# Causal masking of the row-maximum pass in the attention: moved from the tensor engine to the vector engine's reduction

A Trainium2 kernel in raw Bass, reviewed for correctness before it was run.

## The reference

~~~python
import numpy as np
import jax
import jax.numpy as jnp
def _softmax(x, axis=-1):
    return jax.nn.softmax(x, axis=axis)
def _gelu(x):
    return jax.nn.gelu(x, approximate=True)
def _silu(x):
    return jax.nn.silu(x)
def _sigmoid(x):
    return jax.nn.sigmoid(x)
def _layernorm(x, axis=-1, eps=1e-05):
    m = jnp.mean(x, axis=axis, keepdims=True)
    v = jnp.var(x, axis=axis, keepdims=True)
    return (x - m) / jnp.sqrt(v + eps)
def _scatter_add(tgt, idx, src, axis=0):
    return tgt.at[idx].add(src)
def _segment_sum(src, seg, n):
    return jax.ops.segment_sum(src, seg, n)
kernel_name = 'mk_macaron_d1_jaxref_r8_b58ce0'
def setup_inputs(seed: int=0):
    np.random.seed(seed)
    _w = jnp.asarray
    def _L0_attn_setup():
        import jax, jax.numpy as jnp
        import numpy as np
        D_MODEL, N_HEADS, N_KV, HEAD_DIM, D_LAT = (128, 8, 2, 128, 32)
        N_REP = N_HEADS // N_KV
        B, T = (2, 256)
        key = jax.random.key(seed)
        ks = jax.random.split(key, 8)
        s = lambda fan_in: 1.0 / np.sqrt(fan_in)
        return {'x': jax.random.normal(ks[0], (B, T, D_MODEL), jnp.float32), 'wq': jax.random.normal(ks[1], (D_MODEL, N_HEADS * HEAD_DIM), jnp.float32) * s(D_MODEL), 'wk_down': jax.random.normal(ks[2], (D_MODEL, N_KV * D_LAT), jnp.float32) * s(D_MODEL), 'wv_down': jax.random.normal(ks[3], (D_MODEL, N_KV * D_LAT), jnp.float32) * s(D_MODEL), 'wk_up': jax.random.normal(ks[4], (D_LAT, HEAD_DIM), jnp.float32) * s(D_LAT), 'wv_up': jax.random.normal(ks[5], (D_LAT, HEAD_DIM), jnp.float32) * s(D_LAT), 'wo': jax.random.normal(ks[6], (N_HEADS * HEAD_DIM, D_MODEL), jnp.float32) * s(N_HEADS * HEAD_DIM)}
    _L0_attn_in = _L0_attn_setup()
    def _L0_ffn_setup():
        import jax, jax.numpy as jnp
        import numpy as np
        TOP_K = 2
        EPS = 1e-10
        key = jax.random.key(seed)
        k1, k2, k3, k4 = jax.random.split(key, 4)
        B, S, H, E = (4, 256, 128, 8)
        tokens = jax.random.normal(k1, (B, S, H), dtype=jnp.float32)
        router_w = jax.random.normal(k2, (E, H), dtype=jnp.float32) * (1.0 / np.sqrt(H))
        router_b = jax.random.normal(k3, (E,), dtype=jnp.float32) * 0.01
        expert_weights = jax.random.normal(k4, (E, H, H), dtype=jnp.float32) * (1.0 / np.sqrt(H))
        return {'tokens': tokens, 'router_w': router_w, 'router_b': router_b, 'expert_weights': expert_weights}
    _L0_ffn_in = _L0_ffn_setup()
    _d = {'L0_attn_x': _L0_attn_in['x'], 'L0_attn_wq': _L0_attn_in['wq'], 'L0_attn_wk_down': _L0_attn_in['wk_down'], 'L0_attn_wv_down': _L0_attn_in['wv_down'], 'L0_attn_wk_up': _L0_attn_in['wk_up'], 'L0_attn_wv_up': _L0_attn_in['wv_up'], 'L0_attn_wo': _L0_attn_in['wo'], 'L0_ffn_router_w': _L0_ffn_in['router_w'], 'L0_ffn_router_b': _L0_ffn_in['router_b'], 'L0_ffn_expert_weights': _L0_ffn_in['expert_weights']}
    _x0 = _d['L0_attn_x']
    _d['L0_attn_x'] = jax.random.normal(jax.random.fold_in(jax.random.key(seed), 1), (4, 1024, 128), dtype=_x0.dtype)
    del _x0
    return _d
def reference(L0_attn_x, L0_attn_wq, L0_attn_wk_down, L0_attn_wv_down, L0_attn_wk_up, L0_attn_wv_up, L0_attn_wo, L0_ffn_router_w, L0_ffn_router_b, L0_ffn_expert_weights):
    def _L0_attn_ref(x, wq, wk_down, wv_down, wk_up, wv_up, wo):
        import jax, jax.numpy as jnp
        import numpy as np
        D_MODEL, N_HEADS, N_KV, HEAD_DIM, D_LAT = (128, 8, 2, 128, 32)
        N_REP = N_HEADS // N_KV
        B, T = (2, 256)
        Bq, Tq, _ = x.shape
        scale = HEAD_DIM ** (-0.5)
        q = (x @ wq).reshape(Bq, Tq, N_KV, N_REP, HEAD_DIM)
        k_lat = (x @ wk_down).reshape(Bq, Tq, N_KV, D_LAT)
        v_lat = (x @ wv_down).reshape(Bq, Tq, N_KV, D_LAT)
        k = jnp.einsum('bkhl,ld->bkhd', k_lat, wk_up)
        v = jnp.einsum('bkhl,ld->bkhd', v_lat, wv_up)
        scores = jnp.einsum('bqhrd,bkhd->bhrqk', q, k) * scale
        causal = jnp.tril(jnp.ones((Tq, Tq), dtype=bool))
        scores = jnp.where(causal, scores, jnp.finfo(scores.dtype).min)
        probs = jax.nn.softmax(scores, axis=-1)
        y = jnp.einsum('bhrqk,bkhd->bqhrd', probs, v)
        y = y.reshape(Bq, Tq, N_HEADS * HEAD_DIM)
        return y @ wo
    def _L0_ffn_ref(tokens, router_w, router_b, expert_weights):
        import jax, jax.numpy as jnp
        import numpy as np
        TOP_K = 2
        EPS = 1e-10
        B, S, H = tokens.shape
        E = expert_weights.shape[0]
        logits = jnp.einsum('bsh,eh->bse', tokens, router_w) + router_b
        probs = jax.nn.softmax(logits, axis=-1)
        top_p, top_i = jax.lax.top_k(probs, TOP_K)
        w = top_p / (jnp.sum(top_p, axis=-1, keepdims=True) + EPS)
        x = tokens.reshape(-1, H)
        idx = top_i.reshape(-1, TOP_K)
        wf = w.reshape(-1, TOP_K)
        y_all = jnp.einsum('nh,ehd->ned', x, expert_weights)
        y_k = jnp.take_along_axis(y_all, idx[:, :, None], axis=1)
        out = jnp.einsum('nk,nkh->nh', wf, y_k)
        acc = jnp.clip(jnp.sum(wf, axis=-1), EPS, None)
        out = (out / acc[:, None]).reshape(B, S, H)
        scale = 1.0 + jnp.sum(w, axis=-1, keepdims=True) * EPS
        return out * scale
    x = L0_attn_x
    x = x + 0.5 * _L0_ffn_ref(_layernorm(x, axis=-1), L0_ffn_router_w, L0_ffn_router_b, L0_ffn_expert_weights)
    x = x + _L0_attn_ref(_layernorm(x, axis=-1), L0_attn_wq, L0_attn_wk_down, L0_attn_wv_down, L0_attn_wk_up, L0_attn_wv_up, L0_attn_wo)
    x = x + 0.5 * _L0_ffn_ref(_layernorm(x, axis=-1), L0_ffn_router_w, L0_ffn_router_b, L0_ffn_expert_weights)
    return x
_drawn_inputs = setup_inputs
def setup_inputs(seed=0):
    import zlib
    import numpy as np
    out = dict(_drawn_inputs(seed))
    spreads = {}
    factors = {}
    for name, (base, spread) in spreads.items():
        noise = np.random.default_rng([zlib.crc32(name.encode()), seed]).standard_normal(out[name].shape)
        drawn = base * np.exp(spread * noise) if base else spread * noise
        out[name] = jnp.asarray(drawn.astype(out[name].dtype))
    for name, factor in factors.items():
        out[name] = (out[name] * factor).astype(out[name].dtype)
    return out
~~~

## The kernel before

This version passed the check below.

Parts that the change does not touch are left out, as marked.

~~~python
from collections import defaultdict, namedtuple
from contextlib import ExitStack
import concourse.bass as bass
from concourse import mybir
F32 = mybir.dt.float32
F32R = mybir.dt.float32r
BF16 = mybir.dt.bfloat16
FP16 = mybir.dt.float16
ALU = mybir.AluOpType
ACT = mybir.ActivationFunctionType
AX = mybir.AxisListType
NB, T, D = 4, 1024, 128
P = 128
NT = T // P
CH = 512
NC = T // CH
TC = CH // P
NN = NB * NC
NE = 8
NH, NKV, DL = 8, 2, 32
NR = NH // NKV
SCALE = float(D) ** -0.5
LN_EPS = 1e-5
EPS = 1e-10
MASKED = -1e30
MROW = 3 * DL
KROWS = MROW + 2
MUNIT = 64.0
TINY = 1e-30
QUADS = [(c, g) for c in range(NC) for g in range(NKV)]
NQ = len(QUADS)
QTILES = [TC * (c + 1) for c, g in QUADS]
QSTART = [NR * sum(QTILES[:q]) for q in range(NQ)]
NS = NR * sum(QTILES)
NG = sum(QTILES)
GSTART = [sum(QTILES[:q]) for q in range(NQ)]
NALL = NB * NS
NMX, NST, NFB = 2, 2, 2
MX, ST, OB, DB, FB = 0, 2, 4, 5, 6
NPG = 4
PV_LAG = 3
HALF = NE // 2
STAT_STEPS = 7
GATE_STEPS = 27
N_DMA = 16
CONST_STEPS = 9
Pace = namedtuple("Pace", "bn stats stat_slots power xn xt xt_step logits route route_slots y "
                          "bn_1 stats_1 power_1 xn_1 xt_1 key query query_step value")
QUICK = Pace(bn=0, stats=1, stat_slots=2, power=3, xn=4, xt=7, xt_step=0, logits=10, route=11, route_slots=4, y=16,
             bn_1=4, stats_1=14, power_1=16, xn_1=17, xt_1=20, key=23, query=24, query_step=1, value=27)
WIDE = Pace(bn=0, stats=3, stat_slots=2, power=6, xn=9, xt=14, xt_step=2, logits=20, route=23, route_slots=6, y=33,
            bn_1=4, stats_1=14, power_1=17, xn_1=19, xt_1=22, key=26, query=27, query_step=2, value=31)
PER_TILE = 3
Unit = namedtuple("Unit", "f index n count start pace")
FRONT = [Unit(0, 0, 0, 1, -70, QUICK), Unit(0, 1, 1, 1, -46, QUICK)] \
    + [Unit(0, b + 1, b * NC, NC, (b - 1) * NS - 11, WIDE) for b in range(1, NB)]
BACK = [Unit(1, b, b * NC, NC, (b + 1) * NS + (48 if b < NB - 2 else 14), WIDE) for b in range(NB - 1)] \
    + [Unit(1, NB - 1, NN - 2, 1, NALL - NS + 60, QUICK), Unit(1, NB, NN - 1, 1, NALL + 11, QUICK)]
UNITS = sorted(FRONT + BACK, key=lambda u: u.start + u.pace.y)
UNIT = {(u.f, u.n + i): u for u in UNITS for i in range(u.count)}
TILES = [(u.f, u.n + i, t) for u in UNITS for i in range(u.count) for t in range(TC)]
TILE = {k: i for i, k in enumerate(TILES)}
LO, HI = -72, NALL + 48
# ... lines 64 to 69 left out
PLAN = defaultdict(list)
for _u in UNITS:
# ... lines 72 to 77 left out
    for _i in range(_u.count):
# ... lines 79 to 86 left out
        for _t in range(TC):
            _y = tile_slot(_u.f, _n, _t)
            PLAN["y", _y].append((_u.f, _n, 2 * _t))
            PLAN["y", _y + 1].append((_u.f, _n, 2 * _t + 1))
            PLAN["scale", _y + 1].append((_u.f, _n, _t))
            PLAN["combine", _y + 2].append((_u.f, _n, _t))
            PLAN["finish", _y + 3].append((_u.f, _n, _t))
# ... lines 94 to 133 left out
GROUPS = [(b, q, j) for b in range(NB) for q in range(NQ) for j in range(QTILES[q])]
GROUP = {g: i for i, g in enumerate(GROUPS)}
# ... lines 136 to 144 left out
MAXIMA = [(b, q) + m for b in range(NB) for q in range(NQ) for m in max_blocks(q)]
# ... lines 146 to 153 left out
MAX_AT = {}
for _m in range(NALL):
    MAX_AT.setdefault(max_slot(_m), []).append(_m)
def quad_maxima(Q):
    b, q = divmod(Q, NQ)
    return b * NS + QSTART[q] + NR * QTILES[q]
def row_slot(Q):
    return max_slot(quad_maxima(Q) - 1) + 2
ROW_AT, END_AT, PV_AT = {}, {}, {}
# ... lines 163 to 167 left out
MX_USES, FB_HOME = [], {}
NOBODY = (None, LO)
FB_HELD = {FB + _i: NOBODY for _i in range(NFB)}
FB_EXTRA = {ST + _i: NOBODY for _i in range(NST)}
def take_home(s, use, until):
    held = {**FB_HELD, **FB_EXTRA} if s < -4 or s > NALL + 2 else FB_HELD
    home = min(sorted(held), key=lambda k: held[k][1])
    assert held[home][1] <= s, (use, held, s)
    FB_HOME[use] = home, held[home][0]
    (FB_HELD if home in FB_HELD else FB_EXTRA)[home] = use, until
for _s in range(LO, HI):
    if _s == 0:
        SCORES_AFTER = [FB_EXTRA[ST + _i][0] for _i in range(NST)]
        FB_EXTRA = {ST + _i: (("scores", NALL), NALL) for _i in range(NST)}
    if _s in ROW_AT:
        MX_USES.append(("row", ROW_AT[_s]))
    MX_USES += [("block", m) for m in MAX_AT.get(_s, [])]
    for _n, _t in PLAN["join", _s]:
        if _t == 0:
# ... lines 187 to 189 left out
    for _n in PLAN["key", _s]:
        take_home(_s, ("k", _n), _s + 1)
    for _n, _g in PLAN["query", _s]:
        take_home(_s, ("q", _n, _g), _s + 1)
    for _n in PLAN["value", _s]:
        take_home(_s, ("v", _n), _s + 1)
    for _l, _n in PLAN["xt", _s]:
        take_home(_s, ("xt", _l, _n), _s + 2)
    for _f, _n in PLAN["logits", _s]:
        _u = UNIT[_f, _n]
        if _n == _u.n:
            take_home(_s, ("logits", _f, _n), _u.start + _u.pace.route + _u.pace.route_slots - 1)
    for _f, _n, _j in PLAN["y", _s]:
        take_home(_s, ("y", _f, _n, _j), _s + 1)
MX_USE = {u: i for i, u in enumerate(MX_USES)}
def need(engine, semaphore, value):
    if value > 0:
        engine.wait_ge(semaphore, value)
def macaron(nc, x, wq, wk_down, wv_down, wk_up, wv_up, wo, router_w, router_b, experts, out):
    ctx = ExitStack()
    with ctx:
        def sb(name, shape, dt=F32):
            return ctx.enter_context(nc.sbuf_tensor(name, shape, dt))
        def sem(name):
            return ctx.enter_context(nc.semaphore(name))
        def sems(name, n):
            return [sem(f"{name}{i}") for i in range(n)]
        bank = [ctx.enter_context(nc.psum_tensor(f"bank{i}", [P, CH], F32)) for i in range(8)]
        ident = sb("ident", [P, P])
        ident_b = sb("ident_b", [P, P], BF16)
        mask_qk = sb("mask_qk", [P, P], BF16)
        mask_kq = sb("mask_kq", [P, P], BF16)
        ones = sb("ones", [P, DL])
        ones_row = sb("ones_row", [2, P])
        rank = sb("rank", [P, NE])
        half_power = sb("half_power", [P, NT])
        rb_sb = sb("rb_sb", [P, NE])
        upT = sb("upT", [P, 2 * DL])
        aq_hi = sb("aq_hi", [P, NH * DL], F32R)
        aq_lo = sb("aq_lo", [P, NH * DL], F32R)
        down_hi = sb("down_hi", [P, 2 * NKV * DL], F32R)
        down_lo = sb("down_lo", [P, 2 * NKV * DL], F32R)
        we_hi = sb("we_hi", [P, NE * D], F32R)
        we_lo = sb("we_lo", [P, NE * D], F32R)
        rw_parts = sb("rw_parts", [P, 2 * NE], F32R)
        wo_lat = sb("wo_lat", [P, NKV, D])
        peak = sb("peak", [P, 2])
        peaks = sb("peaks", [2, 4])
        unit = sb("unit", [P, 2])
        per_unit = sb("per_unit", [P, 2])
        exp_scale = sb("exp_scale", [P, 1])
        x0 = sb("x0", [P, NC, TC, D])
        x1 = sb("x1", [P, 2, NT, D])
        x2 = sb("x2", [P, 2 * NC, TC, D])
        prob = sb("prob", [P, NPG, NR, CH])
        den_t = sb("den_t", [P, CH])
        r_t = sb("r_t", [P, CH])
        wq_sb, wo_sb = (x2[:, i * NC:(i + 1) * NC].rearrange("p c t d -> p (c t) d") for i in range(2))
        wqT = x1[:, 1]
        wk_up_sb, wv_up_sb, rw_sb = den_t[0:DL, 0:D], den_t[0:DL, D:2 * D], den_t[0:NE, 2 * D:3 * D]
        down_sb = r_t[:, 0:2 * NKV * DL]
# ... lines 251 to 257 left out
        xn = sb("xn", [P, 4, TC, D])
        xT_hi = sb("xT_hi", [P, 4, CH], F32R)
        xT_lo = sb("xT_lo", [P, 4, CH], F32R)
        g_l = sb("g_l", [P, NT, NE])
        g_s = sb("g_s", [P, NT, NE])
# ... lines 263 to 268 left out
        pair_sum = sb("pair_sum", [P, 2, 2, D])
        q_hi = sb("q_hi", [P, 2, NKV, CH], FP16)
        q_lo = sb("q_lo", [P, 2, NKV, CH], FP16)
        k_hi = sb("k_hi", [NKV * DL, 2, CH], FP16)
        k_lo = sb("k_lo", [NKV * DL, 2, CH], FP16)
        q_stack = sb("q_stack", [KROWS, NC, NH, CH], FP16)
        k_stack = sb("k_stack", [KROWS, 2, NKV, T], FP16)
        v_lat = sb("v_lat", [P, 2, NT, NKV, DL])
        m_part = sb("m_part", [P, 2, 2, NR, TC])
        m_fin = sb("m_fin", [P, 2, NR, TC])
        mT_hi = sb("mT_hi", [NR * TC, 2, P], FP16)
        mT_lo = sb("mT_lo", [NR * TC, 2, P], FP16)
        rec = sb("rec", [P, CH // DL])
        o_sb = sb("o_sb", [P, CH])
        yT = sb("yT", [P, NKV, T])
        small_loaded = sem("small_loaded")
# ... lines 285 to 336 left out
        STACK_DMAS = 3 * (NR + 1)
# ... lines 338 to 350 left out
        def route_bank(u):
# ... lines 352 to 356 left out
            return home[:, 0:nt * 2 * NE].rearrange("p (t e) -> p t e", t=nt), part, small
        def mx_bank(use):
            return bank[MX + MX_USE[use] % NMX]
        def fb_bank(use):
# ... lines 361 to 372 left out
        def _(sp):
# ... lines 374 to 387 left out
            def stack_keys(n, g):
# ... lines 389 to 392 left out
                for i, part in enumerate((k_hi, k_hi, k_lo)):
                    sp.dma_start(k_stack[i * DL:(i + 1) * DL, b % 2, g, cols(c)],
                                 part[rows, n % 2, :]).then_inc(stacked[c * NKV + g], N_DMA)
            def stack_queries(n, g, r):
                b, c = divmod(n, NC)
                q = c * NKV + g
                sp.wait_ge(qlo_ready, n * NKV + g + 1)
                need(sp, st_done, (b - 1) * NS + QSTART[q] + NR * QTILES[q])
                rows = slice(r * DL, (r + 1) * DL)
                for i, part in enumerate((q_hi, q_lo, q_hi)):
                    sp.dma_start(q_stack[i * DL:(i + 1) * DL, c, g * NR + r, :],
                                 part[rows, n % 2, g, :]).then_inc(stacked[q], N_DMA)
            def stack_maxima(Q):
                c, g = QUADS[Q % NQ]
                sp.wait_ge(mlo_ready, Q + 1)
                for i, part in enumerate((mT_hi, mT_lo)):
                    sp.dma_start(q_stack[MROW + i:MROW + i + 1, c, g * NR:(g + 1) * NR, :],
                                 part[:, Q % 2, :]).then_inc(m_row[Q % NQ], N_DMA)
            for s in range(LO, HI):
                if s in ROW_AT:
                    stack_maxima(ROW_AT[s])
                for n, g in PLAN["stack_keys", s]:
                    stack_keys(n, g)
                for n, g, r in PLAN["stack_queries", s]:
                    if n or r < NR // 2:
                        stack_queries(n, g, r)
                for n in PLAN["load", s]:
                    if n + 2 < NN:
                        sp.wait_ge(dve_picked, (TILE[0, n, TC - 1] + 1) * HALF)
                        load(n + 2)
                for n in PLAN["store", s]:
                    sp.wait_ge(tile_done, TILE[1, n, TC - 1] + 1)
                    sp.dma_start(tokens(out, n), x2[:, n % 4]).then_inc(stored[n % 4], N_DMA)
            for i in range(4):
                sp.wait_ge(stored[i], NN // 4 * N_DMA)
        @block.gpsimd
        def _(pool):
            steps = [0]
            def step(ins):
                ins.then_inc(const_step, 1)
                steps[0] += 1
                pool.wait_ge(const_step, steps[0])
            def select(out, base, pattern, cm, op=ALU.not_equal, fill=1.0):
                step(nc.gpsimd.affine_select(out=out, in_=out, compare_op=op, fill=fill, base=base,
                                             pattern=pattern, channel_multiplier=cm))
            step(nc.gpsimd.memset(ident[:], 0.0))
            select(ident[:], 0, [[-1, P]], 1)
            step(nc.gpsimd.memset(half_power[:], -0.5))
            step(nc.gpsimd.memset(ident_b[:], 0.0))
            select(ident_b[:], 0, [[-1, P]], 1)
            step(nc.gpsimd.memset(mask_qk[:], 0.0))
            select(mask_qk[:], 0, [[-1, P]], 1, ALU.is_ge, MASKED)
            step(nc.gpsimd.memset(mask_kq[:], 0.0))
            select(mask_kq[:], 0, [[1, P]], -1, ALU.is_ge, MASKED)
            assert steps[0] == CONST_STEPS
            def norm_power(l, n, chunks):
                at, run = norm_tiles(l, n, chunks), runs(l, n)
                pool.wait_ge(stat_step[l], run * STAT_STEPS)
                nc.gpsimd.tensor_tensor(rstd[:, l, at], var_eps[:, l, at], half_power[:, 0:chunks * TC], ALU.pow)\
                    .then_inc(rstd_step[l], 1)
                pool.wait_ge(rstd_step[l], run * 2 - 1)
                nc.gpsimd.tensor_tensor(shift[:, l, at], neg_mean[:, l, at], rstd[:, l, at], ALU.mult)\
                    .then_inc(rstd_step[l], 1)
            def finish_tile(f, n, t):
                tile = TILE[f, n, t]
                if t == 0 and f == 0:
                    need(pool, x2_ready, n - 3)
                pair = pair_sum[:, tile % 2]
                pool.wait_ge(act_picked, (tile + 1) * HALF)
                pool.wait_ge(dve_picked, (tile + 1) * HALF)
                nc.gpsimd.tensor_tensor(pair, dve_sum[:, tile % 2, 1:3], scaled[:, tile % 2, 2:4], ALU.add)\
                    .then_inc(pair_step, 1)
                pool.wait_ge(pair_step, 2 * tile + 1)
                nc.gpsimd.tensor_tensor(pair[:, 0], pair[:, 0], pair[:, 1], ALU.add).then_inc(pair_step, 1)
                pool.wait_ge(pair_step, 2 * tile + 2)
                nc.gpsimd.tensor_tensor(x_out(f, n)[:, t, :], pair[:, 0], dve_sum[:, tile % 2, 0], ALU.add)\
                    .then_inc(tile_done, 1)
            def normalise(Q):
                b, q = divmod(Q, NQ)
                c, g = QUADS[q]
                pool.wait_ge(o_copied, Q + 1)
                pool.wait_ge(den_step, 3 * Q + 3)
                need(pool, attn_done, b * NC + c - 1)
                nc.gpsimd.tensor_tensor(yT[:, g, cols(c)], o_sb[:], r_t[:], ALU.mult).then_inc(y_ready, 1)
            for s in range(LO, HI):
# ... lines 478 to 483 left out
                for f, n, t in PLAN["finish", s]:
                    finish_tile(f, n, t)
        @block.scalar
        def _(act):
            def copy(dst, src, scale=1.0):
                return nc.scalar.activation(dst, src, ACT.Copy, scale=scale)
            def prepare_small():
                act.wait_ge(prep_pe, 1)
# ... lines 492 to 508 left out
            def standardise(l, n, half):
# ... lines 510 to 515 left out
                for t in range(2 * half, 2 * half + 2):
                    at = n * TC + t
                    nc.scalar.activation(xn[:, xt_home(l, n), t, :], x_in(l, n)[:, t, :], ACT.Identity,
                                         bias=shift[:, l, at:at + 1],
                                         scale=rstd[:, l, at:at + 1]).then_inc(xn_ready[l], 1)
            def high_part(l, n):
                if l == 0:
# ... lines 523 to 532 left out
            def scale_tile(f, n, t):
# ... lines 534 to 538 left out
                for i in range(HALF):
                    nc.scalar.activation(scaled[:, tile % 2, i, :],
                                         fb_bank(("y", f, n, 2 * t))[:, i * D:(i + 1) * D], ACT.Copy,
                                         scale=gate_of(f, n, t)[:, i:i + 1]).then_inc(act_picked, 1)
            def keys(n):
                b, c = divmod(n, NC)
# ... lines 545 to 567 left out
            def exponent(n):
# ... lines 569 to 575 left out
                nc.scalar.activation(into, bank[ST + n % NST][:, 0:w], ACT.Exp,
                                     scale=exp_scale[:, 0:1]).then_inc(p_ready, 1)
            def maxima_high(Q):
                act.wait_ge(mT_psum, Q + 1)
                need(act, m_row[(Q - 2) % NQ], ((Q - 2) // NQ + 1) * 2 * N_DMA)
                copy(mT_hi[:, Q % 2, :], mx_bank(("row", Q))[0:NR * TC, 0:P], 1.0 / MUNIT).then_inc(mhi_ready, 1)
            def output(Q):
                b, q = divmod(Q, NQ)
# ... lines 584 to 615 left out
        def _(dve):
            V = nc.vector
# ... lines 618 to 620 left out
            V.memset(ones_row[:], 1.0).then_inc(set_up, 1)
            V.memset(k_stack[MROW:KROWS, :, :, :], -MUNIT).then_inc(set_up, 1)
            def low(dst, src, hi):
                return V.tensor_tensor(dst, src, hi.bitcast(F32), ALU.subtract)
            def scaled_low(dst, src, scale, hi):
                return V.scalar_tensor_tensor(out=dst, in0=src, scalar=scale, in1=hi, op0=ALU.mult, op1=ALU.subtract)
            def prepare_small():
# ... lines 628 to 636 left out
            def prepare_rest():
                dve.wait_ge(prep_act, 7)
                V.tensor_reduce(out=peak[:, 0:1], in_=bank[OB][:, 0:NH * DL], op=ALU.max, axis=AX.X,
                                apply_absolute_value=True).then_inc(peak_step, 1)
                V.tensor_reduce(out=peak[:, 1:2], in_=down_sb[:, 0:NKV * DL], op=ALU.max, axis=AX.X,
                                apply_absolute_value=True).then_inc(peak_step, 1)
                low(aq_lo[:], bank[OB][:, 0:NH * DL], aq_hi[:]).then_inc(prep_dve, 1)
            def prepare_units():
                dve.wait_ge(peak_pe, 1)
                V.reduce_max(peaks[:, 0:1], bank[MX][0:2, 0:P], AX.X).then_inc(peak_step, 1)
                dve.wait_ge(peak_step, 3)
                V.tensor_scalar(peaks[:, 2:4], ident[0:2, 0:2], peaks[:, 0:1], TINY, ALU.mult, ALU.max)\
# ... lines 649 to 680 left out
            def routing(u, lo, hi):
# ... lines 682 to 698 left out
                step(0, None, V.tensor_tensor, s_l, logits[:, :, 0:NE], bias_b, ALU.add)
                step(1, 0, V.tensor_tensor, p_l, logits[:, :, NE:2 * NE], s_l, ALU.add)
                step(2, 1, V.reduce_max, r0, p_l, AX.X)
                step(3, 2, V.tensor_tensor, s_s, p_l, per_expert(r0), ALU.subtract)
                step(4, 2, V.tensor_tensor, p_s, p_l, per_expert(r0), ALU.subtract)
                step(5, 4, V.scalar_tensor_tensor, out=p_k, in0=p_s, scalar=0.0, in1=rank_b,
                     op0=ALU.is_ge, op1=ALU.mult)
                step(6, 5, V.reduce_max, r1, p_k, AX.X)
                step(7, 6, V.tensor_tensor, s_1, p_k, per_expert(r1), ALU.is_equal)
                step(8, 7, V.scalar_tensor_tensor, out=p_2, in0=s_1, scalar=-3e38, in1=p_s,
                     op0=ALU.mult, op1=ALU.add)
                step(9, 8, V.reduce_max, r2, p_2, AX.X)
                step(10, 8, V.reduce_sum, r4, s_e, AX.X)
                step(11, 9, V.tensor_tensor, p_k, p_2, per_expert(r2), ALU.is_ge)
                step(12, 11, V.tensor_tensor, p_k, p_k, rank_b, ALU.mult)
                step(13, 12, V.reduce_max, r1, p_k, AX.X)
                step(14, 13, V.tensor_tensor, p_2, p_k, per_expert(r1), ALU.is_equal)
                step(15, 14, V.tensor_tensor, p_l, p_2, s_1, ALU.add)
                step(16, 15, V.tensor_tensor, s_l, p_l, s_e, ALU.mult)
                step(17, 16, V.reduce_sum, p_5, s_l, AX.X)
                step(18, 17, V.scalar_tensor_tensor, out=r4, in0=r4, scalar=EPS, in1=p_5,
                     op0=ALU.mult, op1=ALU.add)
                step(19, 18, V.reciprocal, r4, r4)
                step(20, 19, V.tensor_tensor, p_5, p_5, r4, ALU.mult)
                step(21, 20, V.tensor_scalar, r6, p_5, EPS, 2.0, ALU.max, ALU.mult)
                step(22, 20, V.tensor_scalar, p_7, p_5, EPS, 1.0, ALU.mult, ALU.add)
                step(23, 21, V.reciprocal, r6, r6)
                step(24, 22, V.tensor_tensor, p_7, p_7, r4, ALU.mult)
# ... lines 727 to 731 left out
            def combine(f, n, t):
# ... lines 733 to 735 left out
                need(dve, tile_done, tile - 1)
                dve.wait_ge(y_done, 2 * tile + 2)
                sums = [dve_sum[:, tile % 2, i, :] for i in range(3)]
                addends = [x_in(2 * f, n)[:, t, :], scaled[:, tile % 2, 0, :], scaled[:, tile % 2, 1, :], sums[0]]
                for e in range(HALF):
                    if e == 1:
                        dve.wait_ge(act_picked, tile * HALF + 2)
                    if e == HALF - 1:
                        dve.wait_ge(dve_picked, tile * HALF + 1)
                    V.scalar_tensor_tensor(out=sums[e % 3], in0=fb_bank(("y", f, n, 2 * t + 1))[:, e * D:(e + 1) * D],
                                           scalar=gate_of(f, n, t)[:, HALF + e:HALF + e + 1], in1=addends[e],
                                           op0=ALU.mult, op1=ALU.add).then_inc(dve_picked, 1)
            def chains(s, part):
                for u, i in PLAN["route", s]:
                    k, parts = i * 3 + part, u.pace.route_slots * 3
                    routing(u, GATE_STEPS * k // parts, GATE_STEPS * (k + 1) // parts)
                for i in range(2):
                    k, parts = i * 3 + part, 6
                    lo, hi = STAT_STEPS * k // parts, STAT_STEPS * (k + 1) // parts
                    for u in PLAN["stats", s - i]:
                        statistics(2 * u.f, u.n, u.count, lo, hi)
                    for n in PLAN["stats_1", s - i]:
                        statistics(1, n, 1, lo, hi)
            def reduce(m):
                b, q, i, r, k, w = MAXIMA[m]
                Q, c = b * NQ + q, QUADS[q][0]
                into = (m_part[:, Q % 2, k // CH] if c else m_fin[:, Q % 2])[:, r, i % TC:i % TC + 1]
                if m == quad_maxima(Q) - NR * QTILES[q]:
                    need(dve, mT_psum, Q - 1)
                dve.wait_ge(mx_done, m + 1)
                V.reduce_max(into, mx_bank(("block", m))[:, 0:w], AX.X).then_inc(mx_red, 1)
            def merge(Q):
                dve.wait_ge(mx_red, quad_maxima(Q))
                V.tensor_tensor(m_fin[:, Q % 2], m_part[:, Q % 2, 0], m_part[:, Q % 2, 1], ALU.max)\
                    .then_inc(m_merged, 1)
            def maxima_low(Q):
                dve.wait_ge(mhi_ready, Q + 1)
                scaled_low(mT_lo[:, Q % 2, :], mx_bank(("row", Q))[0:NR * TC, 0:P], 1.0 / MUNIT, mT_hi[:, Q % 2, :])\
                    .then_inc(mlo_ready, 1)
            def denominators(Q, step):
                if step == 0:
                    b, q = divmod(Q, NQ)
                    dve.wait_ge(pv_done, GROUP[b, q, QTILES[q] - 1] + 1)
                    V.transpose(den_t[:], bank[DB][:]).then_inc(den_step, 1)
                elif step == 1:
                    dve.wait_ge(den_step, 3 * Q + 1)
                    V.reciprocal(rec[:], den_t[:, 0:CH:DL]).then_inc(den_step, 1)
                else:
                    dve.wait_ge(den_step, 3 * Q + 2)
                    need(dve, y_ready, Q)
                    V.transpose(r_t[:].rearrange("p (n l) -> p n l", l=DL),
                                rec[:].unsqueeze(2).to_broadcast([P, CH // DL, DL])).then_inc(den_step, 1)
            def join(n):
                dve.wait_ge(attn_done, n + 1)
                need(dve, stored[n % 4], n // 4 * N_DMA)
                V.tensor_tensor(x_in(2, n), fb_bank(("join", n))[:].rearrange("p (t d) -> p t d", t=TC), x_in(1, n),
                                ALU.add).then_inc(x2_ready, 1)
            for s in range(LO, HI):
                chains(s, 0)
                if s - 1 in END_AT:
                    denominators(END_AT[s - 1], 0)
# ... lines 797 to 810 left out
                for l, n in PLAN["bn", s]:
                    if l == 0:
                        dve.wait_ge(x_loaded[n % 2], (n // 2 + 1) * N_DMA)
                    else:
                        dve.wait_ge(x2_ready, n + 1)
                    halves(l, n, range(TC))
# ... lines 817 to 843 left out
        def _(pe):
# ... lines 845 to 853 left out
            def prepare_rest():
                pe.wait_ge(wq_loaded, N_DMA)
                for n in range(2):
                    for i in range(NH // 2):
                        last = nc.tensor.transpose(bank[(MX + 1, DB)[n]][:, i * P:(i + 1) * P], wq_sb[:, n * NH // 2 + i, :],
                                                   ident[:])
                    last.then_inc(prep_pe, 1)
                pe.wait_ge(prep_act, 6)
                for h in range(NH):
                    last = mm(bank[OB][:, h * DL:(h + 1) * DL], wqT[:, h, :], upT[:, 0:DL],
                              start=True, stop=True)
                last.then_inc(prep_pe, 1)
                pe.wait_ge(wo_loaded, N_DMA)
                for h in range(NH):
                    g, r = divmod(h, NR)
                    last = mm(bank[MX + 1][r * DL:(r + 1) * DL, g * D:(g + 1) * D], upT[:, DL:2 * DL], wo_sb[:, h, :],
                              start=True, stop=True)
                last.then_inc(prep_pe, 1)
            def prepare_units():
                pe.wait_ge(peak_step, 2)
                nc.tensor.transpose(bank[MX][0:2, 0:P], peak[:], ident[:]).then_inc(peak_pe, 1)
                pe.wait_ge(peak_step, 4)
                mm(bank[MX][:, 0:2], ones_row[:], peaks[:, 2:4], start=True, stop=True).then_inc(peak_pe, 1)
            prepare_small()
            def take_mx(use):
# ... lines 879 to 881 left out
                if n >= NMX:
                    what, i = MX_USES[n - NMX]
                    if what == "block":
                        pe.wait_ge(mx_red, i + 1)
                    else:
                        pe.wait_ge(mlo_ready, i + 1)
                return mx_bank(use)
            def release(use):
# ... lines 890 to 900 left out
                elif what == "y":
                    f, m, j = of
                    pe.wait_ge(dve_picked if j % 2 else act_picked, (TILE[f, m, j // 2] + 1) * HALF)
                elif what == "k":
                    pe.wait_ge(klo_ready, of[0] + 1)
# ... lines 906 to 912 left out
            def three(dst, lhs, rhs):
                mm(dst, lhs[0], rhs[0], start=True, stop=False)
                mm(dst, lhs[0], rhs[1], start=False, stop=False)
                return mm(dst, lhs[1], rhs[0], start=False, stop=True)
            def both(hi, lo, *at):
                return hi[at], lo[at]
            def x_part(l, n, lo=0, hi=CH):
                return both(xT_hi, xT_lo, slice(None), xt_home(l, n), slice(lo, hi))
            def transposes(l, n):
                into = take_fb(("xt", l, n))
                pe.wait_ge(xn_ready[l], (n + 1) * TC)
                for i in range(TC):
                    last = nc.tensor.transpose(into[:, i * P:(i + 1) * P], xn[:, xt_home(l, n), i, :], ident[:])
                last.then_inc(xT_psum[l], 1)
            def router(f, n):
                u = UNIT[f, n]
                logits = take_fb(("logits", f, n)) if n == u.n else fb_bank(("logits", f, u.n))
                if f == 0 and n == 0:
                    pe.wait_ge(prep_dve, 1)
                pe.wait_ge(xlo_ready[2 * f], n + 1)
                for t in range(TC):
                    hi, lo = x_part(2 * f, n, t * P, (t + 1) * P)
                    k = (n - u.n) * TC + t
                    into = logits[:, k * 2 * NE:(k + 1) * 2 * NE]
                    mm(into, hi, rw_parts[:], start=k == 0, stop=False, skip_group_check=True)
                    last = mm(into[:, 0:NE], lo, rw_parts[:, 0:NE], start=False, stop=k == u.count * TC - 1,
                              skip_group_check=True)
                last.then_inc(logits_done[f], 1)
            def expert_products(f, n, j):
                t, half = divmod(j, 2)
                if (f, n, j) == (0, 0, 0):
                    pe.wait_ge(prep_dve, 3)
                three(take_fb(("y", f, n, j))[:], x_part(2 * f, n, t * P, (t + 1) * P),
                      both(we_hi, we_lo, slice(None), cols(half))).then_inc(y_done, 1)
            nk = NKV * DL
            def key_projection(n):
                if n == 0:
                    pe.wait_ge(prep_act, 8)
                    pe.wait_ge(prep_dve, 4)
                into = take_fb(("k", n))
                pe.wait_ge(xlo_ready[1], n + 1)
                three(into[0:nk, :], (down_hi[:, 0:nk], down_lo[:, 0:nk]), x_part(1, n)).then_inc(k_done, 1)
            def query_projection(n, g):
                three(take_fb(("q", n, g))[:], both(aq_hi, aq_lo, slice(None), slice(g * P, (g + 1) * P)),
                      x_part(1, n)).then_inc(q_done, 1)
            def value_projection(n):
                into = take_fb(("v", n))
                for t in range(TC):
                    last = three(into[:, t * nk:(t + 1) * nk], x_part(1, n, t * P, (t + 1) * P),
                                 (down_hi[:, nk:], down_lo[:, nk:]))
                last.then_inc(v_done, 1)
            def maxima_row(Q):
                into = take_mx(("row", Q))
                if QUADS[Q % NQ][0]:
                    pe.wait_ge(m_merged, (Q // NQ) * NKV + Q % NKV + 1)
                else:
                    pe.wait_ge(mx_red, quad_maxima(Q))
                nc.tensor.transpose(into[0:NR * TC, 0:P], m_fin[:, Q % 2].rearrange("p r i -> p (r i)"), ident[:])\
                    .then_inc(mT_psum, 1)
            def maximum(m):
                b, q, i, r, k, w = MAXIMA[m]
                c, g = QUADS[q]
                diagonal = k + w == (i + 1) * P
                into = take_mx(("block", m))
                if m == quad_maxima(b * NQ + q) - NR * QTILES[q]:
                    pe.wait_ge(stacked[q], (b + 1) * STACK_DMAS * N_DMA)
                last = mm(into[:, 0:w], q_stack[0:MROW, c, g * NR + r, (i % TC) * P:(i % TC + 1) * P],
                          k_stack[0:MROW, b % 2, g, k:k + w], start=True, stop=not diagonal)
                if diagonal:
                    last = mm(into[:, w - P:w], ident_b[:], mask_qk[:], start=False, stop=True)
                last.then_inc(mx_done, 1)
            def scores(n):
                b, q, j, r, off = score(n)
                c, g = QUADS[q]
                if j == 0 and r == 0:
                    pe.wait_ge(m_row[q], (b + 1) * 2 * N_DMA)
                if n < NST:
                    release(SCORES_AFTER[n])
                else:
                    pe.wait_ge(p_ready, n - NST + 1)
                into = bank[ST + n % NST]
                last = mm(into[:, 0:CH - off], k_stack[:, b % 2, g, j * P:(j + 1) * P],
                          q_stack[:, c, g * NR + r, off:CH], start=True, stop=not on_diagonal(q, j))
                if on_diagonal(q, j):
                    last = mm(into[:, 0:P], ident_b[:], mask_kq[:], start=False, stop=True)
                last.then_inc(st_done, 1)
            def weighted_values(b, q, j):
                c, g = QUADS[q]
                off = first_query(q, j)
                first, final = j == 0, j == QTILES[q] - 1
                weights = prob[:, GROUP[b, q, j] % NPG]
                if first:
                    need(pe, o_copied, b * NQ + q)
                    need(pe, den_step, (b * NQ + q - 1) * 3 + 1)
                    pe.wait_ge(v_ready, b * NC + c + 1)
                pe.wait_ge(p_ready, group_end(b, q, j) + 1)
                for r in range(NR):
                    mm(bank[OB][r * DL:(r + 1) * DL, off:CH], v_lat[:, b % 2, j, g, :], weights[:, r, 0:CH - off],
                       start=first, stop=final)
                for r in range(NR):
                    last = mm(bank[DB][r * DL:(r + 1) * DL, off:CH], ones[:], weights[:, r, 0:CH - off],
                              start=first, stop=final)
                last.then_inc(pv_done, 1)
            def join(n, i):
                b, c = divmod(n, NC)
                into = fb_bank(("join", n)) if i else take_fb(("join", n))
                if i == 0:
                    pe.wait_ge(y_ready, b * NQ + (c + 1) * NKV)
                t = c * TC + i
                for g in range(NKV):
                    last = mm(into[:, i * D:(i + 1) * D], yT[:, g, t * P:(t + 1) * P], wo_lat[:, g, :],
                              start=g == 0, stop=g == NKV - 1)
                if i == TC - 1:
                    last.then_inc(attn_done, 1)
            for s in range(LO, HI):
                if s in ROW_AT:
# ... lines 1029 to 1055 left out
_INS = ["L0_attn_x", "L0_attn_wq", "L0_attn_wk_down", "L0_attn_wv_down", "L0_attn_wk_up", "L0_attn_wv_up",
        "L0_attn_wo", "L0_ffn_router_w", "L0_ffn_router_b", "L0_ffn_expert_weights"]
def kernel(**inputs):
# ... lines 1059 to 1063 left out
    for name in _INS:
        a = np.ascontiguousarray(inputs[name])
        arrays[f"in_{name}"] = a
        args.append(nc.dram_tensor(f"in_{name}", a.shape, mybir.dt.from_np(a.dtype), kind="ExternalInput").ap())
    out = nc.dram_tensor("out_x", (NB, T, D), F32, kind="ExternalOutput").ap()
# ... lines 1069 to 1072 left out
~~~

## The change

The row-maximum pass used a second matmul on every diagonal block to add the causal mask in PSUM before the vector engine reduced it. This version drops that matmul and lets the vector engine add the mask and take the maximum in one fused instruction, so the tensor engine does one matmul per block. The mask becomes a 512-column fp32 buffer, zero except for the triangle in its last 128 columns, so that one right-aligned slice serves every block width. Blocks off the diagonal keep the plain `reduce_max`.

~~~diff
--- before.py
+++ after.py
@@ -22,8 +22,9 @@
 SCALE = float(D) ** -0.5
 LN_EPS = 1e-5
 EPS = 1e-10
 MASKED = -1e30
+LOWEST = -3e38
 MROW = 3 * DL
 KROWS = MROW + 2
 MUNIT = 64.0
 TINY = 1e-30
@@ -216,9 +217,10 @@
             return [sem(f"{name}{i}") for i in range(n)]
         bank = [ctx.enter_context(nc.psum_tensor(f"bank{i}", [P, CH], F32)) for i in range(8)]
         ident = sb("ident", [P, P])
         ident_b = sb("ident_b", [P, P], BF16)
-        mask_qk = sb("mask_qk", [P, P], BF16)
+        mask_qk = sb("mask_qk", [P, CH])
+        masked = sb("masked", [P, CH])
         mask_kq = sb("mask_kq", [P, P], BF16)
         ones = sb("ones", [P, DL])
         ones_row = sb("ones_row", [2, P])
         rank = sb("rank", [P, NE])
@@ -440,9 +442,9 @@
             step(nc.gpsimd.memset(half_power[:], -0.5))
             step(nc.gpsimd.memset(ident_b[:], 0.0))
             select(ident_b[:], 0, [[-1, P]], 1)
             step(nc.gpsimd.memset(mask_qk[:], 0.0))
-            select(mask_qk[:], 0, [[-1, P]], 1, ALU.is_ge, MASKED)
+            select(mask_qk[:, CH - P:CH], 0, [[-1, P]], 1, ALU.is_ge, MASKED)
             step(nc.gpsimd.memset(mask_kq[:], 0.0))
             select(mask_kq[:], 0, [[1, P]], -1, ALU.is_ge, MASKED)
             assert steps[0] == CONST_STEPS
             def norm_power(l, n, chunks):
@@ -762,9 +764,14 @@
                 into = (m_part[:, Q % 2, k // CH] if c else m_fin[:, Q % 2])[:, r, i % TC:i % TC + 1]
                 if m == quad_maxima(Q) - NR * QTILES[q]:
                     need(dve, mT_psum, Q - 1)
                 dve.wait_ge(mx_done, m + 1)
-                V.reduce_max(into, mx_bank(("block", m))[:, 0:w], AX.X).then_inc(mx_red, 1)
+                seen = mx_bank(("block", m))[:, 0:w]
+                if k + w == (i + 1) * P:
+                    V.tensor_tensor_reduce(out=masked[:, 0:w], in0=seen, in1=mask_qk[:, CH - w:CH], op0=ALU.add,
+                                           op1=ALU.max, scale=1.0, scalar=LOWEST, accum_out=into).then_inc(mx_red, 1)
+                else:
+                    V.reduce_max(into, seen, AX.X).then_inc(mx_red, 1)
             def merge(Q):
                 dve.wait_ge(mx_red, quad_maxima(Q))
                 V.tensor_tensor(m_fin[:, Q % 2], m_part[:, Q % 2, 0], m_part[:, Q % 2, 1], ALU.max)\
                     .then_inc(m_merged, 1)
@@ -971,17 +978,13 @@
                     .then_inc(mT_psum, 1)
             def maximum(m):
                 b, q, i, r, k, w = MAXIMA[m]
                 c, g = QUADS[q]
-                diagonal = k + w == (i + 1) * P
                 into = take_mx(("block", m))
                 if m == quad_maxima(b * NQ + q) - NR * QTILES[q]:
                     pe.wait_ge(stacked[q], (b + 1) * STACK_DMAS * N_DMA)
-                last = mm(into[:, 0:w], q_stack[0:MROW, c, g * NR + r, (i % TC) * P:(i % TC + 1) * P],
-                          k_stack[0:MROW, b % 2, g, k:k + w], start=True, stop=not diagonal)
-                if diagonal:
-                    last = mm(into[:, w - P:w], ident_b[:], mask_qk[:], start=False, stop=True)
-                last.then_inc(mx_done, 1)
+                mm(into[:, 0:w], q_stack[0:MROW, c, g * NR + r, (i % TC) * P:(i % TC + 1) * P],
+                   k_stack[0:MROW, b % 2, g, k:k + w], start=True, stop=True).then_inc(mx_done, 1)
             def scores(n):
                 b, q, j, r, off = score(n)
                 c, g = QUADS[q]
                 if j == 0 and r == 0:
~~~

## The check

The check is the build for the chip, then a run in the instruction-level simulator with its race detector on. The run must end, and the outputs must be finite and agree with the reference within bounds. The ways it can end:

A. it passes
B. a data race: two accesses to the same memory (SBUF, PSUM or DRAM) that nothing orders, a PSUM bank conflict among them
C. a semaphore race: a wait that different increments can meet, or an increment or clear that is not ordered with a wait and can change what the wait sees
D. deadlock or hang: instructions wait on each other for ever, whether the build finds the cycle, the simulator stops, or the run times out
E. NaN or inf turns up in an output or on the way
F. wrong values: finite, but they differ from the reference by more than the check allows
G. a read of memory that was never written or still holds another tile's data, or an access out of bounds
H. the build refuses the kernel: no space, an operand or instruction that the hardware rules do not allow, or a check of the builder such as low-precision accumulation
I. the chip stops the program with an error

## The review, before the run

**Mask contents.** Pool zeroes all of `mask_qk`, then runs `select(mask_qk[:, CH - P:CH], 0, [[-1, P]], 1, ALU.is_ge, MASKED)`. Inside that view the value is p − y, so keys after the query get −1e30. A diagonal block has `k + w == (i + 1) * P`, so its last 128 columns are key tile i. `mask_qk[:, CH - w:CH]` puts the triangle exactly there for w = 128, 256, 384 and 512. In the second chunk, the k = 0, w = 512 blocks would need i = 3 to count as diagonal, but i runs 4 to 7, so they stay on the plain path. Safe.

**Constant order.** The Pool sequence still has nine steps, so `CONST_STEPS` holds. `mask_qk` now has a DVE reader with no wait of its own on Pool. In the passing version PE read `mask_qk` inside `maximum(0)`, so PE must already wait for that constant by then. DVE follows PE through `dve.wait_ge(mx_done, m + 1)`. Ordered transitively, provided that PE wait was kept; the diff does not touch it.

**Semaphore counts.** `mx_done` still rises once per block, now on the only matmul. `mx_red` rises once per block in either branch. `take_mx`, `merge` and `maxima_row` see the same totals: 16 blocks per first-chunk quad, 32 per second-chunk quad, and 96 per batch. No new wait, so no new cycle.

**PSUM.** The single matmul has `start=True, stop=True` over 0:w, and the reduction reads only 0:w. The fused instruction takes one PSUM input and one SBUF input, within the limit the Trainium skill (PSUM page) gives for VectorE. The bank is reused only after `mx_red`.

**Space.** The change adds 3,840 bytes per partition. The visible buffers total about 160 KiB, below the roughly 208 KiB usable.

**Numerics.** The add is fp32, and an allowed score gets an exact zero. A masked score becomes about −1e30, which cannot win because each row has its own key. The seed `LOWEST` of −3e38 loses to everything. `into` is overwritten from the seed, not accumulated onto unwritten memory, if `scalar` is the initial value as its name suggests.

**The new scratch `masked`: least trusted.** It is one buffer, and every diagonal reduction writes `masked[:, 0:w]` from column 0, so any two such writes overlap in at least 128 columns. Nobody reads it, but it is a real write.

What orders reduction m after reduction m − 1? DVE waits only for `mx_done >= m + 1`. PE's block m waited in `take_mx` for the use `NMX` = 2 places earlier, typically `mx_red >= m - 1`, which is the end of reduction m − 2. Nothing waits for reduction m − 1.

All 16 blocks of a first-chunk quad are diagonal, so this happens at once. Blocks 0 and 1 take the two MX banks with no wait on `mx_red` at all. Reductions 0 and 1 then write `masked` back to back with only DVE program order between them.

The rest of the kernel does not lean on program order for such reuse. `pair_sum` is touched only by Pool, yet is doubled on `tile % 2` and ordered through `tile_done`. `rec` is covered by the `den_step` count, and each dependent routing step waits on an earlier one. The Trainium skill (VectorE page) says consecutive DVE operations are not ordered for a read after write without a semaphore. It does not say that two writes can go wrong, and the queue is FIFO, so a detector that trusts one engine's write order would accept this. One that asks for completion of the earlier write reports a write-after-write race. `masked[:, m % 2]` would fit the ordering the two MX banks already provide.

**Remaining doubt.** `tensor_tensor_reduce` with `max` as the accumulating operator appears nowhere else in the visible code, so a builder refusal is possible.

Chances: A 36%, B 50%, C 1%, D 1%, E 1%, F 3%, G 1%, H 6%, I 1%.

Forecast: B

## The result

The version failed with a data race.

~~~text
RaceCondition: Single-core race (core 0)
WRITE(masked) without proper synchronization with prior op WRITE(masked) which is DVE instruction #148, but this WRITE is only synchronized with DVE instructions through #144.
Prior Instruction I-3084 : DVE TENSOR_TENSOR_REDUCE_ADD_MAX wait:S[mx_done]>=2 out=[dt.float32@masked_set:[[512, 128], [1, 128]], dt.float32@m_fin_set+4:[[32, 128], [1, 1]]] in=[dt.float32@bank1_set:[[512, 128], [1, 128]], dt.float32@mask_qk_set+384:[[512, 128], [1, 128]], -300000000000000000000000000000000000000, 1] isa_opcode=174 verify=True op_name=TENSOR_TENSOR_REDUCE_ADD_MAX rd1_en=True subdim=0 shape=CustomDveShape.TTSS imm2=0.0 row=1 perf_max=0 stateful=False 
Current Instruction I-3086 : DVE TENSOR_TENSOR_REDUCE_ADD_MAX wait:S[mx_done]>=3 out=[dt.float32@masked_set:[[512, 128], [1, 128]], dt.float32@m_fin_set+8:[[32, 128], [1, 1]]] in=[dt.float32@bank0_set:[[512, 128], [1, 128]], dt.float32@mask_qk_set+384:[[512, 128], [1, 128]], -300000000000000000000000000000000000000, 1] isa_opcode=174 verify=True op_name=TENSOR_TENSOR_REDUCE_ADD_MAX rd1_en=True subdim=0 shape=CustomDveShape.TTSS imm2=0.0 row=1 perf_max=0 stateful=False 
~~~

## The repair

A later version passed the same check. Against the failing version:

~~~diff
--- before.py
+++ after.py
@@ -213,19 +213,19 @@
             return ctx.enter_context(nc.sbuf_tensor(name, shape, dt))
         def sem(name):
             return ctx.enter_context(nc.semaphore(name))
         def sems(name, n):
             return [sem(f"{name}{i}") for i in range(n)]
         bank = [ctx.enter_context(nc.psum_tensor(f"bank{i}", [P, CH], F32)) for i in range(8)]
         ident = sb("ident", [P, P])
         ident_b = sb("ident_b", [P, P], BF16)
         mask_qk = sb("mask_qk", [P, CH])
-        masked = sb("masked", [P, CH])
+        masked = sb("masked", [P, 2, CH])
         mask_kq = sb("mask_kq", [P, P], BF16)
         ones = sb("ones", [P, DL])
         ones_row = sb("ones_row", [2, P])
         rank = sb("rank", [P, NE])
         half_power = sb("half_power", [P, NT])
         rb_sb = sb("rb_sb", [P, NE])
         upT = sb("upT", [P, 2 * DL])
         aq_hi = sb("aq_hi", [P, NH * DL], F32R)
         aq_lo = sb("aq_lo", [P, NH * DL], F32R)
@@ -761,19 +761,20 @@
             def reduce(m):
                 b, q, i, r, k, w = MAXIMA[m]
                 Q, c = b * NQ + q, QUADS[q][0]
                 into = (m_part[:, Q % 2, k // CH] if c else m_fin[:, Q % 2])[:, r, i % TC:i % TC + 1]
                 if m == quad_maxima(Q) - NR * QTILES[q]:
                     need(dve, mT_psum, Q - 1)
                 dve.wait_ge(mx_done, m + 1)
                 seen = mx_bank(("block", m))[:, 0:w]
                 if k + w == (i + 1) * P:
-                    V.tensor_tensor_reduce(out=masked[:, 0:w], in0=seen, in1=mask_qk[:, CH - w:CH], op0=ALU.add,
+                    need(dve, mx_red, m - 1)
+                    V.tensor_tensor_reduce(out=masked[:, m % 2, 0:w], in0=seen, in1=mask_qk[:, CH - w:CH], op0=ALU.add,
                                            op1=ALU.max, scale=1.0, scalar=LOWEST, accum_out=into).then_inc(mx_red, 1)
                 else:
                     V.reduce_max(into, seen, AX.X).then_inc(mx_red, 1)
             def merge(Q):
                 dve.wait_ge(mx_red, quad_maxima(Q))
                 V.tensor_tensor(m_fin[:, Q % 2], m_part[:, Q % 2, 0], m_part[:, Q % 2, 1], ALU.max)\
                     .then_inc(m_merged, 1)
             def maxima_low(Q):
                 dve.wait_ge(mhi_ready, Q + 1)
~~~

## Which parts matter

Each of these was run through the same check:

- only the part of the repair at lines 222 to 222 (from `masked = sb("masked", [P, CH])`) of the failing version: was refused by the build ("IndexError: slice (Some(0), Some(128), None) for dimension 1 is out of range [0, 2] for [128, 2, 512] /   line 1072, in kernel: macaron(nc, *args, out) /   line 617, in macaron: @block.vector")
- only the part of the repair at lines 770 to 770 (from `V.tensor_tensor_reduce(out=masked[:, 0:w], in0=seen, in1=mask_qk[:, CH`) of the failing version: was refused by the build ("IndexError: too many indices for AP: access pattern is 2-dimensional, but 3 were indexed /   line 1073, in kernel: macaron(nc, *args, out) /   line 617, in macaron: @block.vector")

## Why

The fault is one scratch buffer written by consecutive vector instructions. The old `V.reduce_max(into, ...)` wrote only `into`, a separate column for each block of a quad. `V.tensor_tensor_reduce(out=masked[:, 0:w], ...)` also has a full-width output. Every diagonal block sends it to the same columns of `masked`, starting at column 0.

The message can be placed by its waits. `dve.wait_ge(mx_done, m + 1)` turns `wait:S[mx_done]>=2` into m = 1 and `>=3` into m = 2. The second outputs agree. A row of `m_fin` over r has stride TC = 4, so `m_fin_set+4` is r = 1, i = 0, and `+8` is r = 2, i = 0. The inputs agree as well: with two MX banks, use 1 lies in `bank1` and use 2 is back in `bank0`. Both instructions write `masked` with pattern `[1, 128]`.

Reduction 2 waits only for PE's block 2. In `take_mx`, use 2 looks at the use `NMX` = 2 earlier, which is block 0, and runs `pe.wait_ge(mx_red, i + 1)` with i = 0. That establishes that reduction 0 has finished and says nothing of reduction 1. The tool states the same gap: the prior write is DVE instruction #148, while the current one is synchronised only through #144. Program order on the vector engine does not count for the detector.

The existing waits order a reduction after the one two places before it but not after the one just before it, so with no further wait the scratch needs two copies, as many as there are MX banks. The repair provides that with `sb("masked", [P, 2, CH])` and `masked[:, m % 2, 0:w]`. Reductions m and m − 1 now write different halves. Earlier diagonal reductions on the same half have index m − 2 or lower.

The new `need(dve, mx_red, m - 1)` waits directly for reductions 0 to m − 2. By the code, PE has already waited for as much. The use two places after block m − 2 waited for its reduction, and that use is no later than block m. The wait therefore looks redundant beside the doubling, but the doubling without it was not run. The repair is a real ordering; it does not hide the conflict.

The two partial runs separate less than they seem to. Each was refused by the build, because the new shape and the new index do not fit each other's old form. They show that the two edits belong together. They do not test the added wait, which travelled with the index edit: that refusal is reported at line 1073, one line later than the other.

By the code, keeping one buffer and waiting `need(dve, mx_red, m)` should also order the writes, at the price of serialising them; not run.

The wider `mask_qk`, the removed PE matmul, the `LOWEST` seed and the counts of `mx_done` and `mx_red` have nothing to do with the report. The repair leaves them unchanged and passes.

The evidence does not settle which instruction #144 is. Nor does it settle why the report names reductions 1 and 2 rather than 0 and 1. Some wait between the first two may have ordered them.

## On a chip

The output should take no harm from this overlap: `masked` is new in this change and its only use is as that `out`, so nobody reads whichever write lands last. This rests on the code; the Trainium skill's VectorE page measures stale reads after unsynchronised same-engine writes but gives no measurement of two overlapping writes, and no chip run is shown.

## The review in hindsight

The forecast was B, and it was right in cause and buffer. The deciding step was to ask what orders reduction m after reduction m − 1, and to answer it from `take_mx`: the PE wait reaches back `NMX` = 2 uses, "which is the end of reduction m − 2. Nothing waits for reduction m − 1." The tool's gap between #144 and #148 has this form. Treating an output that nobody reads as "a real write" was equally necessary.

One detail was not borne out. The review said "Reductions 0 and 1 then write `masked` back to back with only DVE program order between them." The reported pair is 1 and 2. No instruction count supported the words "back to back". The DVE loop also runs `chains` and other work around the reductions, and such work can carry waits of its own. The general rule for m held; the named instance was not the one the tool reported.

The proposed `masked[:, m % 2]` is in the repair, together with a direct wait on `mx_red` that the review did not ask for. The doubt that the builder might refuse `tensor_tensor_reduce` with `max` proved empty: the instruction was built and simulated.

## What to carry to other kernels

When a reduction is replaced by a fused instruction, list every output of the new instruction, including an elementwise one that nobody reads. Each is a write that must be ordered against other accesses of the same memory, and the race detector does not accept program order on the vector engine as that ordering. Find how far back the existing waits reach, here two uses because there are two PSUM banks, and check that every earlier write to the same scratch bytes lies at least that far back or is waited for.
